# A change to a kernel

A Trainium2 kernel in raw Bass. Each change is traced through the code before it is run; then its result is given, and at the end why.

## The inputs

From the reference program:

~~~python
kernel_name = 'mk_adaln_attn_ffn_d1_seqx_r4_ed4c62'
~~~

The reference program's inputs, by name, type and shape:

~~~text
x: float32 [128, 64, 1024]
itok_B_0_15: int32 [128]
L0_cond_weights: float32 [16, 64, 64]
L0_attn_Wqkv: float32 [1024, 768]
L0_attn_bqkv: float32 [768]
L0_attn_Wo: float32 [256, 1024]
L0_attn_bo: float32 [1024]
L0_cond2_weight: float32 [16, 1024, 1024]
L0_ffn_W: float32 [1024, 1024]
L0_ffn_b: float32 [1024]
L0_ffn_A: float32 [64, 1024]
L0_ffn_B: float32 [1024, 64]
L0_ffn_gate_w: float32 [4, 1024]
L0_ffn_gate_b: float32 [4]
~~~

## The kernel

This version passes the check below. Parts that the changes do not touch are left out, as marked.

~~~python
from contextlib import ExitStack
import concourse.bass as bass
from concourse import mybir
F32, F16, I32 = mybir.dt.float32, mybir.dt.float16, mybir.dt.int32
ALU = mybir.AluOpType
ACT = mybir.ActivationFunctionType
AX = mybir.AxisListType
P = 128
S = 64
T = 1024
K = T // P
DH = 256
NC = 16
R = 64
RANKS = (8, 16, 32, 64)
G4 = len(RANKS)
RG = R + G4
BT = K * S
PT2 = 2 * BT
GR = 2 * PT2
RING = 4
PART = 2
STAGE = 2
UNIT = PART * T
TS = 4
PIECES = ((0, T), (T, T + T // 2), (T + T // 2, 2 * T))
NPC = len(PIECES)
SX = 16.0
SZ = 4.0
SC = 16.0
SW = 256.0
SP = 256.0
SU = 32.0
SO = SZ * SU
SQ = SZ * SC
EXP_SCALE = 1.0 / (SQ * SQ * DH ** 0.5)
MASKED = -1.0e30
B_QK, B_V, B_O, B_F, NBIAS = 0, 4, 6, 14, 22
def wait(eng, sem, i, a, b):
    if isinstance(i, int):
        if a * i + b > 0:
            eng.wait_ge(sem, a * i + b)
    else:
        assert a + b > 0, "the first looped step would wait for nothing: peel it"
        eng.wait_ge(sem, a * i + b)
def build(nc, NB, x_in, ids_in, wc_in, wqkv_in, wo_in, w2_in, w_in, ag_in, bl_in, bias_in, gb_in, out, x1, ws):
    NP = NB // 2
    GA = NP // 2
    IA = GA // 2
    NSL, GB, IB = NP, GA, IA
    assert GA % RING == 0 and NB <= P
    HALF, NLOAD = NB // 2, NC + 1
    UNITS_A, UNITS = NC * TS, NC * TS + K // PART
    assert UNITS_A == NP
    FA = 8 * GA
    ctx = ExitStack()
    with ctx:
        def sb(name, shape, dt):
            return ctx.enter_context(nc.sbuf_tensor(name, shape, dt))
        def sem(name):
            return ctx.enter_context(nc.semaphore(name))
# ... lines 62 to 70 left out
        NQ = 3 * DH
# ... lines 72 to 75 left out
        wo_h = wa[:, o0:o0 + 2 * T].rearrange("p (k n) -> p k n", k=2)
        wo_l = wa[:, o0 + 2 * T:o0 + 4 * T].rearrange("p (k n) -> p k n", k=2)
        ag = sb("ag", [P, K, 2 * RG], F16)
        bl_h = sb("bl_h", [P, T], F16)
        bl_l = sb("bl_l", [P, T], F16)
        xs = sb("xs", [P, 2, K, 2 * P], F16)
        zh_flat = sb("zh", [P, 2 * NQ], F16)
        zl_flat = sb("zl", [P, 2 * NQ], F16)
        zh = zh_flat[:, :].rearrange("p (r n) -> p r n", r=2)
        zl = zl_flat[:, :].rearrange("p (r n) -> p r n", r=2)
        qkh = sb("qkh", [P, 4, P], F16)
        qkl = sb("qkl", [P, 4, P], F16)
        wcf = sb("wcf", [P, 4, 2 * P], F32)
        wch = sb("wch", [P, 2, 2 * P], F16)
        wcl = sb("wcl", [P, 2, 2 * P], F16)
        sm = sb("sm", [P, P], F32)
# ... lines 92 to 94 left out
        pth = sb("pth", [P, P], F16)
        ptl = sb("ptl", [P, P], F16)
        uh = sb("uh", [P, P], F16)
        ul = sb("ul", [P, P], F16)
        oh = sb("oh", [P, 2, 2, 2 * P], F16)
        ol = sb("ol", [P, 2, 2, 2 * P], F16)
        tt = zh_flat[:, 0:8 * P].bitcast(F32).rearrange("p (r m n) -> p r m n", r=2, m=2)
        yf = zl_flat[:, 0:8 * P].bitcast(F32).rearrange("p (r m n) -> p r m n", r=2, m=2)
        y_flat = sb("y", [P, 8 * K * P], F16)
        yhl = y_flat[:, :].rearrange("p (r k n) -> p r k n", r=2, k=K)
        yh, yl = yhl[:, :, :, 0:2 * P], yhl[:, :, :, 2 * P:4 * P]
        gt = sb("gt", [P, RG], F32)
        gs = sb("gs", [P, 2, RG], F32)
        gb = sb("gb", [P, 2, G4], F32)
# ... lines 109 to 122 left out
        bias = sb("bias", [P, NBIAS], F32)
        biasq = sb("biasq", [P, 6], F32)
# ... lines 125 to 129 left out
        def carve(rows_, n):
            taken[0] += n
            assert taken[0] <= 2 * K * P
            return scratch[0:rows_, taken[0] - n:taken[0]]
# ... lines 134 to 153 left out
        E_, CNT, ONE, UPTO, USED = (per_c[:, n:n + 1] for n in range(5))
        START = [per_c[:, 5 + n:6 + n] for n in range(2)]
        VALID = [per_c[:, 7 + n:8 + n] for n in range(2)]
        KEY = [per_c[:, 9 + n:10 + n] for n in range(2)]
        AT = [per_c[:, 11 + n:12 + n] for n in range(2)]
        late = sb("late", [1, 2], F32)
        order = sb("order", [1, NB + NSL + 3 * NLOAD + 2], I32)
        SRC, NEED, COND, STREAM, AFTER = 0, NB, NB + NSL, NB + NSL + NLOAD, NB + NSL + 2 * NLOAD
        BEGIN = AFTER + NLOAD
        S_OWN, S_SLOT, S_COUNT, S_UPTO, S_KEYS, S_ROWKEYS, S_SEGMENTS = 3, 10, 11, 12, 23, 24, 40
        bank = [ctx.enter_context(nc.psum_tensor(f"bank{n}", [P, 512], F32)) for n in range(8)]
        zps = [[bank[0], bank[1]], [bank[2], bank[3]]]
        qkps, chps, wops = bank[4], bank[5], [bank[6], bank[7]]
        c2ps, fps, gps, trps = bank[0:4], [bank[4], bank[5]], bank[6], bank[7]
        mtps = trps[:, 0:P].bitcast(F16)
        s_ids, s_bias, s_gb = sem("ids_loaded"), sem("biases_loaded"), sem("gate_bias_loaded")
        s_x_first = sem("x_of_pair_0_loaded")
        s_unit = [sem(f"weight_unit_{n}_loaded") for n in ("even", "odd")]
        s_wuh, s_wul = sem("unit_piece_hi"), sem("unit_piece_lo")
        s_us = [sem(f"weight_unit_{n}_stored") for n in ("even", "odd")]
        s_pt = [sem(f"condition_part{t}_loaded") for t in range(TS)]
        s_wh, s_wl = sem("weight_hi_made"), sem("weight_lo_made")
        s_cst, s_pm0, s_zero = sem("constants_made"), sem("pool_memsets"), sem("zeros_made")
        s_bq = sem("scaled_biases")
        s_sort, s_sp = sem("sort_step"), sem("sort_products")
        s_order = sem("order_ready")
        s_x, s_slots = [sem("x_even_loaded"), sem("x_odd_loaded")], sem("first_slots_loaded")
        s_st = [sem("x1_even_stored"), sem("x1_odd_stored")]
        s_last = sem("x1_last_stored")
        s_out = [sem("out_even_stored"), sem("out_odd_stored")]
        s_wc = [sem(f"mix{n}_loaded") for n in range(4)]
        s_xh, s_xl = sem("x_hi"), sem("x_lo")
        s_z, s_zh, s_zl = sem("z_done"), sem("z_hi"), sem("z_lo")
        s_wch, s_wcl = sem("mix_hi"), sem("mix_lo")
        s_qk, s_qkh, s_qkl = sem("qk_done"), sem("qk_hi"), sem("qk_lo")
# ... lines 189 to 194 left out
        s_f, s_ft, s_res = sem("out_chunk_done"), sem("residual_biased"), sem("out_chunk_residual")
# ... lines 196 to 210 left out
                               wo_h[:, k, c], wo_l[:, k, c]))
        chunks.append((ag_in.rearrange("p (k n) -> p k n", k=K), late_f[:, 0:K * RG].rearrange("p (k n) -> p k n", k=K),
                       ag[:, :, 0:RG], ag[:, :, RG:2 * RG]))
        chunks.append((bl_in, late_f[:, T:2 * T], bl_h[:, :], bl_l[:, :]))
        NCH = len(chunks)
        s_chunk = [sem(f"chunk{n}_loaded") for n in range(NCH)]
        def unit_halves(q, final):
            if final is not None:
                return [wf[:, h * K * T + final * UNIT:h * K * T + (final + 1) * UNIT] for h in range(2)]
            return [split_w[:, q % 2, h, :] for h in range(2)]
        def group_cols(g, lo=0, n=GR):
            return xr[:, bass.ds((g % RING) * GR + lo, n)]
        def batch_view(i, q, b):
            v = group_cols(2 * i + q // 2, (q % 2) * PT2 + b * BT, BT)
            return v.rearrange("p (k s) -> p k s", k=K)
        def split_view(q, b, half):
            return xs[:, q % 2, :, half * P + b * S:half * P + (b + 1) * S]
        def chunk_view(g, m):
            return group_cols(g).rearrange("p (b k s) -> p b k s", b=4, k=K)[:, :, m, :]
        def group_before(i, u):
            if u == 1:
                return i, 0
            return None if isinstance(i, int) and i == 0 else (i - 1, 1)
        def out_share(q, n, last):
            if last and q >= 2:
                return [] if q == 2 else [2 * n, 2 * n + 1]
            return [4 * (q % 2) + n]
        def x_ready(eng, i, q, phase_b):
            u = (q // 2) % 2
            n = q // 4
            if phase_b and isinstance(i, int) and i == 0 and q < 2:
                eng.wait_ge(s_slots, 64)
            elif phase_b:
                wait(eng, s_x[u], i, 64, 16 * IA + 64 * (n + u))
            elif isinstance(i, int) and i == 0 and q == 0:
                eng.wait_ge(s_x_first, 16)
            else:
                wait(eng, s_x[u], i, 16, 16 * (n + 1))
        block = ctx.enter_context(nc.Block())
        @block.sync
        def _(sp):
            def load_x(i, u):
                sp.dma_start(group_cols(2 * i + u), x_in[bass.ds(2 * i + u, 1), :, :].rearrange("a p n -> (a p) n")
                             ).then_inc(s_x[u], 16)
            def load_mix(i, q):
                n = q % 4
                wait(sp, s_wcl, i, 4, q - 3)
                sp.sem_inc(s_turn_sp, 1)
                for b in range(2):
                    e = sp.value_load(idr_i[0:1, bass.ds(8 * i + 2 * q + b, 1)], min_val=0, max_val=NC - 1)
                    dst = wcf[b * S:(b + 1) * S, n, :].rearrange("p (t d) -> p t d", t=2)[:, :, b * S:(b + 1) * S]
                    src = wc_in[bass.ds(e, 1), :, :, :].rearrange("a c t d -> (a c) t d")
                    sp.dma_start(dst, src).then_inc(s_wc[n], 16)
            def load_chunk(n):
                src, dst, _, _ = chunks[n]
                sp.dma_start(dst, src).then_inc(s_chunk[n], 16)
            def store_x1(i, u):
                wait(sp, s_res, i, 16, 8 * (u + 1))
                sp.sem_inc(s_turn_sp, 1)
                sp.dma_start(x1[bass.ds(4 * (2 * i + u), 4), :, :].rearrange("b p n -> p b n"),
                             group_cols(2 * i + u).rearrange("p (b n) -> p b n", b=4)).then_inc(s_st[u], 16)
            def load_unit(i, q):
                if isinstance(i, int) and 4 * i + q >= UNITS_A:
                    n = 4 * i + q - UNITS_A
                    src = w_in[:, n * UNIT:(n + 1) * UNIT]
                else:
                    src = w2_in[bass.ds(i, 1), :, q * UNIT:(q + 1) * UNIT].rearrange("a p n -> (a p) n")
                sp.dma_start(stage[:, q % 2, :], src).then_inc(s_unit[q % 2], 16)
            def store_unit(i, q):
                dst = ws[bass.ds(i, 1), :, q, :, :].rearrange("a p h n -> (a p) h n")
                sp.dma_start(dst, split_w[:, q % 2, :, :]).then_inc(s_us[q % 2], 16)
            def unit_turn(i, q, load=True):
                wait(sp, s_wul, i, 4 * NPC, NPC * (q - 1))
                sp.sem_inc(s_turn_sp, 1)
                if q < 2:
                    store_unit(i - 1, q + 2)
                else:
                    store_unit(i, q - 2)
                if load:
                    load_unit(i, q)
            def batches(i, u):
                return [sp.value_load(order[0:1, bass.ds(SRC + 4 * (2 * i + u) + b, 1)], min_val=0, max_val=NB - 1)
                        for b in range(4)]
            sp.dma_start(idr_i[:, :], ids_in.to_broadcast([P, NB])).then_inc(s_ids, 16)
            sp.dma_start(idc_i[0:NB, :], ids_in.rearrange("a b -> b a")).then_inc(s_ids, 16)
            sp.dma_start(group_cols(0, 0, PT2), x_in[0, :, 0:PT2]).then_inc(s_x_first, 16)
            for n in range(2):
                load_chunk(n)
            sp.dma_start(bias[:, :], bias_in).then_inc(s_bias, 16)
            for n in range(2, 5):
                load_chunk(n)
            sp.dma_start(group_cols(0, PT2, PT2), x_in[0, :, PT2:GR]).then_inc(s_x[0], 16)
            sp.wait_ge(s_ids, 32)
            sp.wait_ge(s_zero, 1)
            load_chunk(5)
            load_mix(0, 0)
            for n in range(6, K):
                load_chunk(n)
            load_mix(0, 1)
            for n in range(2):
                sp.sem_inc(s_us[n], 16)
            load_unit(0, 0)
            load_x(0, 1)
            load_unit(0, 1)
            for n in range(K, NCH):
# ... lines 316 to 318 left out
            def body(i, first=False, last=False):
                for u in range(2):
                    if not last:
                        wait(sp, s_st[u], i, 16, 0)
                        sp.sem_inc(s_turn_sp, 1)
                        wait(sp, s_x[u], i, 16, 16)
                        sp.sem_inc(s_turn_sp, 1)
                        load_x(i + 1, u)
# ... lines 327 to 353 left out
            def load_slots(i, u, rs):
                for b, r in enumerate(rs):
                    sp.dma_start(group_cols(2 * i + u, b * BT, BT),
                                 x1[bass.ds(r, 1), :, :].rearrange("a p n -> (a p) n")).then_inc(s_x[u], 16)
            def store_out(i, u):
                rs = batches(i, u)
                wait(sp, s_res, i, 16, FA + 8 * (u + 1))
                sp.sem_inc(s_turn_sp, 1)
                for b, r in enumerate(rs):
                    sp.dma_start(out[bass.ds(r, 1), :, :].rearrange("a p n -> (a p) n"),
                                 group_cols(2 * i + u, b * BT, BT)).then_inc(s_out[u], 16)
# ... lines 365 to 371 left out
            def body_b(i, first=False, last=False):
                for u in range(2):
                    if not last:
                        rs = batches(i + 1, u)
                        wait(sp, s_out[u], i, 64, 0)
                        sp.sem_inc(s_turn_sp, 1)
                        wait(sp, s_x[u], i, 64, 16 * IA + 64 * u)
                        sp.sem_inc(s_turn_sp, 1)
                        load_slots(i + 1, u, rs)
                    if u == 1:
                        store_out(i, 0)
                    elif not first:
                        store_out(i - 1, 1)
            body_b(0, first=True)
            with sp.Fori(1, IB - 1) as i:
                body_b(i)
            body_b(IB - 1, last=True)
            store_out(IB - 1, 1)
            for u in range(2):
                sp.wait_ge(s_out[u], 64 * IB)
        @block.gpsimd
        def _(pool):
            pool.memset(ident[:, :], 0.0).then_inc(s_pm0, 1)
            pool.memset(ones[:, :], 1.0).then_inc(s_pm0, 1)
            pool.memset(ONE, 1.0).then_inc(s_pm0, 1)
            pool.iota(cols[:, 0:1], pattern=[[0, 1]], base=0, channel_multiplier=1,
                      allow_small_or_imprecise_dtypes=True).then_inc(s_cst, 1)
            pool.iota(iota_e[:, :], pattern=[[1, NC]], base=0, channel_multiplier=0,
                      allow_small_or_imprecise_dtypes=True).then_inc(s_cst, 1)
            pool.iota(iota_s[:, :], pattern=[[1, NB]], base=0, channel_multiplier=0,
                      allow_small_or_imprecise_dtypes=True).then_inc(s_cst, 1)
            pool.iota(E_, pattern=[[0, 1]], base=0, channel_multiplier=1,
                      allow_small_or_imprecise_dtypes=True).then_inc(s_cst, 1)
            pool.wait_ge(s_pm0, 3)
            pool.affine_select(out=lower[:, :], in_=ones[:, 0:NB], compare_op=ALU.is_gt, fill=0.0, base=0,
# ... lines 407 to 419 left out
            def link(ins):
                done[0] += 1
                ins.then_inc(s_sort, 1)
                pool.wait_ge(s_sort, done[0])
# ... lines 424 to 472 left out
            PACE = 8
# ... lines 474 to 513 left out
        def _(act):
            Copy, Iden = ACT.Copy, ACT.Identity
            def x_hi(i, q, phase_b=False):
                x_ready(act, i, q, phase_b)
                for b in range(2):
                    last = nc.scalar.activation(split_view(q, b, 0), batch_view(i, q, b), Copy, scale=SX)
                last.then_inc(s_xh, 1)
            def mix_hi(i, q):
                wait(act, s_wc[q % 4], i, 32, 32 * (q // 4 + 1))
                wait(act, s_u, i, 4, q - 1)
                nc.scalar.activation(wch[:, q % 2, :], wcf[:, q % 4, :], Copy, scale=SC).then_inc(s_wch, 1)
            def chunk_hi(n):
                _, src, hi, _ = chunks[n]
                act.wait_ge(s_chunk[n], 16)
                nc.scalar.activation(hi, src, Copy, scale=SW).then_inc(s_wh, 1)
            x_hi(0, 0)
            for n in range(K):
                chunk_hi(n)
                if n == 5:
                    mix_hi(0, 0)
                if n == 6:
                    x_hi(0, 1)
            def unit_hi(i, q, pieces, final=None):
                for c in pieces:
                    if c == 0:
                        wait(act, s_unit[q % 2], i, 32, 16 * (q // 2) + 16)
                        if final is None:
                            wait(act, s_us[q % 2], i, 32, 16 * (q // 2))
                    lo, hi = PIECES[c]
                    nc.scalar.activation(unit_halves(q, final)[0][:, lo:hi], stage[:, q % 2, lo:hi], Copy,
                                         scale=SW).then_inc(s_wuh, 1)
            def out_chunks(i, u, ms, phase_b=False):
                n0 = FA if phase_b else 0
                b0 = B_F if phase_b else B_O
                for m in ms:
                    x_ready(act, i, 2 * u + 1, phase_b)
                    split = (NP if phase_b else 0) + 2 * u + 2
                    wait(act, s_xl, i, 4, split)
                    ring = chunk_view(2 * i + u, m)
                    nc.scalar.activation(ring, ring, Iden, bias=bias[:, b0 + m:b0 + m + 1]).then_inc(s_ft, 1)
            def z_hi(i, q):
                wait(act, s_z, i, 4, q + 1)
                for h in range(2):
                    e = nc.scalar.activation(zh[:, q % 2, h * 384:(h + 1) * 384], zps[q % 2][h][:, 0:384], Copy,
                                             scale=SZ / (SX * SW))
                e.then_inc(s_zh, 1)
            def a_step(i, q, last=False):
                u, j = q // 2, q % 2
                before = group_before(i, u)
                def oo(n):
                    if before:
                        out_chunks(*before, out_share(q, n, last))
                    elif n % 2 == 1:
                        chunk_hi(K + 2 * q + n // 2)
                end = last and q == 3
                if end:
                    oo(0)
                else:
                    unit_hi(i, q, (0, 1))
                wait(act, s_qk, i, 4, q + 1)
                for c in range(4):
                    e = nc.scalar.activation(qkh[:, c, :], qkps[:, c * P:(c + 1) * P], Iden, bias=biasq[:, c:c + 1])
                e.then_inc(s_qkh, 1)
                if not end:
                    mix_hi(i, q + 1)
                unit_hi(i, q, (0,) if end else (2,))
                oo(1 if end else 0)
                wait(act, s_sm, i, 4, q + 1)
                nc.scalar.activation(ex[:, :], sm[:, :], ACT.Exp, bias=soft[:, 0:1], scale=-1.0,
                                     accum_out=soft[:, 1:2]).then_inc(s_e, 1)
                if not (last and q >= 2):
                    x_hi(i, q + 2)
                oo(2 if end else 1)
                wait(act, s_t, i, 4, q + 1)
                nc.scalar.copy(pth[:, :], chps[:, 0:P]).then_inc(s_pth, 1)
                if end:
                    unit_hi(i, q, (1,))
                oo(3 if end else 2)
                wait(act, s_u, i, 4, q + 1)
                nc.scalar.activation(uh[:, :], chps[:, 0:P], Copy, scale=SU / (SC * SP)).then_inc(s_uh, 1)
                if end:
                    unit_hi(i, q, (2,))
                else:
                    z_hi(i, q + 1)
                    oo(3)
                wait(act, s_o, i, 4, q + 1)
                for c in range(2):
                    e = nc.scalar.activation(oh[:, u, c, j * P:(j + 1) * P], chps[:, c * P:(c + 1) * P], Iden,
                                             bias=biasq[:, 4 + c:5 + c])
                e.then_inc(s_oh, 1)
            def a_body(i, last=False):
                for q in range(4):
                    a_step(i, q, last)
# ... lines 607 to 617 left out
            def y_set(i, q, t):
                wait(act, s_c2, i, 16, 4 * q + t + 1 + TS)
                wait(act, s_yf, i, 16, 4 * q + t - 1)
                src = c2ps[t][:, :].rearrange("p (m h n) -> p m h n", m=2, h=2)
                nc.scalar.activation(tt[:, t % 2, :, :], src[:, :, 1, :], Copy, scale=1.0 / SW).then_inc(s_tt, 1)
                wait(act, s_yf, i, 16, 4 * q + t + 1)
                nc.scalar.copy(yh[:, q // 2, 2 * t:2 * t + 2, (q % 2) * P:(q % 2 + 1) * P], yf[:, t % 2, :, :]
                               ).then_inc(s_yh, 1)
            def gate_copy(i, q):
                wait(act, s_g, i, 4, q + 1)
                wait(act, s_gs, i, 4, q)
                nc.scalar.copy(gt[:, :], gps[:, RG:2 * RG]).then_inc(s_gt, 1)
            def gate_exp(i, u):
                wait(act, s_dd, i, 2, u + 1)
                nc.scalar.activation(ee[:, :, :], dd[:, :, :], ACT.Exp).then_inc(s_ee, 1)
            def middle_copy(i, u):
                wait(act, s_mt, i, 2, u + 1)
                nc.scalar.copy(mT[:, :], mtps).then_inc(s_mT, 1)
# ... lines 636 to 664 left out
            def b_body(i, first=False, last=False):
                for q in range(4):
                    b_step(i, q, first, last)
# ... lines 668 to 677 left out
        def _(dve):
# ... lines 679 to 684 left out
            def link(ins):
                done[0] += 1
                ins.then_inc(s_sort, 1)
                dve.wait_ge(s_sort, done[0])
            def dve_copy(n, dst, src):
                dve.wait_ge(s_sp, n)
                return v.tensor_copy(dst, src)
# ... lines 692 to 707 left out
            def unit_lo(i, q, pieces, final=None):
                for c in pieces:
                    wait(dve, s_wuh, i, 4 * NPC, NPC * q + c + 1)
                    lo, hi = PIECES[c]
                    high, low = unit_halves(q, final)
                    v.scalar_tensor_tensor(out=low[:, lo:hi], in0=stage[:, q % 2, lo:hi], scalar=SW,
                                           in1=high[:, lo:hi], op0=ALU.mult, op1=ALU.subtract).then_inc(s_wul, 1)
            def x_lo(i, q, b, phase_b=False):
                x_ready(dve, i, q, phase_b)
                wait(dve, s_xh, i, 4, (NP if phase_b else 0) + q + 1)
                e = v.scalar_tensor_tensor(out=split_view(q, b, 1), in0=batch_view(i, q, b), scalar=SX,
                                           in1=split_view(q, b, 0), op0=ALU.mult, op1=ALU.subtract)
                if b == 1:
                    e.then_inc(s_xl, 1)
            def mix_lo(i, q):
                wait(dve, s_wch, i, 4, q + 1)
                v.scalar_tensor_tensor(out=wcl[:, q % 2, :], in0=wcf[:, q % 4, :], scalar=SC, in1=wch[:, q % 2, :],
                                       op0=ALU.mult, op1=ALU.subtract).then_inc(s_wcl, 1)
            def chunk_lo(n):
                _, src, hi, lo = chunks[n]
                dve.wait_ge(s_wh, n + 1)
                v.scalar_tensor_tensor(out=lo, in0=src, scalar=SW, in1=hi, op0=ALU.mult,
                                       op1=ALU.subtract).then_inc(s_wl, 1)
            link(dve_copy(1, CNT, trps[0:NC, 0:1]))
            for b in range(2):
                x_lo(0, 0, b)
            for n in range(K):
                chunk_lo(n)
                if n == 0:
                    link(dve_copy(2, UPTO, trps[0:NC, 0:1]))
                if n == 5:
                    mix_lo(0, 0)
                if n == 6:
                    for b in range(2):
                        x_lo(0, 1, b)
            def residual(i, u, ms, phase_b=False):
                n0 = FA if phase_b else 0
                for m in ms:
                    wait(dve, s_ft, i, 16, n0 + 8 * u + m + 1)
                    wait(dve, s_f, i, 16, n0 + 8 * u + m + 1)
                    ring = chunk_view(2 * i + u, m)
                    if phase_b:
                        cross = fps[m % 2][:, 2 * P:4 * P].rearrange("p (b s) -> p b s", b=4)
                        v.scalar_tensor_tensor(out=ring, in0=cross, scalar=1.0 / (SX * SW), in1=ring,
                                               op0=ALU.mult, op1=ALU.add).then_inc(s_fs, 1)
                        wait(dve, s_fs, i, 16, 8 * u + m + 1)
                    src, scale = (fps, 1.0 / (SX * SW)) if phase_b else (wops, 1.0 / (SO * SW))
                    v.scalar_tensor_tensor(out=ring, in0=src[m % 2][:, 0:2 * P].rearrange("p (b s) -> p b s", b=4),
                                           scalar=scale, in1=ring, op0=ALU.mult, op1=ALU.add).then_inc(s_res, 1)
            def z_lo(i, q):
                wait(dve, s_zh, i, 4, q + 1)
                for h in range(2):
                    c = slice(h * 384, (h + 1) * 384)
                    e = v.scalar_tensor_tensor(out=zl[:, q % 2, c], in0=zps[q % 2][h][:, 0:384],
                                               scalar=SZ / (SX * SW), in1=zh[:, q % 2, c], op0=ALU.mult,
                                               op1=ALU.subtract)
                e.then_inc(s_zl, 1)
            def a_step(i, q, last=False):
                u, j = q // 2, q % 2
                before = group_before(i, u)
                def oo(n):
                    if before:
                        residual(*before, out_share(q, n, last))
                    elif n % 2 == 1:
                        chunk_lo(K + 2 * q + n // 2)
                end = last and q == 3
                if end:
                    oo(0)
                else:
                    unit_lo(i, q, (0, 1))
                wait(dve, s_qkh, i, 4, q + 1)
                for c in range(4):
                    e = v.scalar_tensor_tensor(out=qkl[:, c, :], in0=qkps[:, c * P:(c + 1) * P],
                                               scalar=biasq[:, c:c + 1], in1=qkh[:, c, :], op0=ALU.add,
                                               op1=ALU.subtract)
                e.then_inc(s_qkl, 1)
                if end:
                    unit_lo(i, q, (0,))
                else:
                    mix_lo(i, q + 1)
                oo(1 if end else 0)
                wait(dve, s_s, i, 4, q + 1)
                dve.sem_inc(s_turn_dve, 1)
                v.tensor_tensor_reduce(out=sm[:, :], in0=chps[:, 0:P], in1=mask[:, :], scale=-EXP_SCALE,
                                       scalar=3.0e38, op0=ALU.add, op1=ALU.min,
                                       accum_out=soft[:, 0:1]).then_inc(s_sm, 1)
                wait(dve, s_e, i, 4, q + 1)
                v.reciprocal(soft[:, 2:3], soft[:, 1:2]).then_inc(s_r, 1)
                wait(dve, s_r, i, 4, q + 1)
                v.tensor_scalar(pn[:, :], ex[:, :], soft[:, 2:3], SP, ALU.mult, ALU.mult).then_inc(s_p, 1)
                if not end:
                    unit_lo(i, q, (2,))
                if not (last and q >= 2):
                    x_lo(i, q + 2, 0)
                oo(2 if end else 1)
                wait(dve, s_pth, i, 4, q + 1)
                v.tensor_tensor(ptl[:, :], chps[:, 0:P], pth[:, :], ALU.subtract).then_inc(s_ptl, 1)
                if not (last and q >= 2):
                    x_lo(i, q + 2, 1)
                if end:
                    unit_lo(i, q, (1,))
                oo(3 if end else 2)
                wait(dve, s_uh, i, 4, q + 1)
                v.scalar_tensor_tensor(out=ul[:, :], in0=chps[:, 0:P], scalar=SU / (SC * SP), in1=uh[:, :],
                                       op0=ALU.mult, op1=ALU.subtract).then_inc(s_ul, 1)
                if end:
                    unit_lo(i, q, (2,))
                else:
                    z_lo(i, q + 1)
                    oo(3)
                wait(dve, s_oh, i, 4, q + 1)
                for c in range(2):
                    e = v.scalar_tensor_tensor(out=ol[:, u, c, j * P:(j + 1) * P], in0=chps[:, c * P:(c + 1) * P],
                                               scalar=biasq[:, 4 + c:5 + c], in1=oh[:, u, c, j * P:(j + 1) * P],
                                               op0=ALU.add, op1=ALU.subtract)
                e.then_inc(s_ol, 1)
            def a_body(i, last=False):
                for q in range(4):
                    a_step(i, q, last)
# ... lines 827 to 837 left out
            def y_set(i, q, t):
                wait(dve, s_yl, i, 16, 4 * q + t - 1)
                wait(dve, s_tt, i, 16, 4 * q + t + 1)
                src = c2ps[t][:, :].rearrange("p (m h n) -> p m h n", m=2, h=2)
                v.scalar_tensor_tensor(out=yf[:, t % 2, :, :], in0=src[:, :, 0, :], scalar=1.0 / SW, in1=tt[:, t % 2, :, :],
                                       op0=ALU.mult, op1=ALU.add).then_inc(s_yf, 1)
                wait(dve, s_yh, i, 16, 4 * q + t + 1)
                c = slice((q % 2) * P, (q % 2 + 1) * P)
                v.tensor_tensor(yl[:, q // 2, 2 * t:2 * t + 2, c], yf[:, t % 2, :, :], yh[:, q // 2, 2 * t:2 * t + 2, c],
                                ALU.subtract).then_inc(s_yl, 1)
            def gate_sum(i, q):
                wait(dve, s_gt, i, 4, q + 1)
                v.tensor_tensor(gs[:, q % 2, :], gps[:, 0:RG], gt[:, :], ALU.add).then_inc(s_gs, 1)
            STEPS = 12
            def gating(i, u, part):
                n = [0 if part == 1 else 5]
                def link(ins):
                    n[0] += 1
                    ins.then_inc(s_chain, 1)
                    wait(dve, s_chain, i, 2 * STEPS, u * STEPS + n[0])
# ... lines 858 to 920 left out
            def b_body(i, first=False, last=False):
                for q in range(4):
                    b_step(i, q, first, last)
# ... lines 924 to 934 left out
        def _(pe):
            mm = nc.tensor.matmul
            def three(dst, pairs):
                n = len(pairs)
                for k, (ah, al, bh, bl) in enumerate(pairs):
                    mm(dst, ah, bh, start=(k == 0), stop=False)
                    mm(dst, ah, bl, start=False, stop=False)
                    e = mm(dst, al, bh, start=False, stop=(k == n - 1))
                return e
            def sort_counts():
                pe.wait_ge(s_cst, 9)
                pe.wait_ge(s_sort, S_OWN)
                mm(trps[0:NC, 0:1], own[0:NB, :], ones[0:NB, 0:1], start=True, stop=True).then_inc(s_sp, 1)
            def sort_upto():
                pe.wait_ge(s_sort, S_COUNT)
                mm(trps[0:NC, 0:1], tri[:, NC:2 * NC], CNT, start=True, stop=True).then_inc(s_sp, 1)
            def sort_keys():
                pe.wait_ge(s_sort, S_KEYS)
                mm(trps[0:NC, 0:2 * NC], ones[0:NC, 0:NC], diag[:, :], start=True, stop=True).then_inc(s_sp, 1)
            def sort_rows():
                pe.wait_ge(s_sort, S_SEGMENTS)
                mm(trps[0:1, 0:NB], cols[0:NB, 0:1], hot[0:NB, :], start=True, stop=True)
                for r, by in enumerate(((E_, E_), (None, ONE), START, (ONE, ONE))):
                    dst = trps[0:1, NB + r * NLOAD:NB + (r + 1) * NLOAD]
                    for u in range(2):
                        if by[u] is not None:
                            mm(dst, by[u], load_hot[u], start=(u == 0 or by[0] is None), stop=(u == 1))
                dst = trps[0:1, NB + 4 * NLOAD:NB + 4 * NLOAD + NSL]
                for u in range(2):
                    last = mm(dst, ONE, begun[u], start=(u == 0), stop=(u == 1))
                last.then_inc(s_sp, 1)
            def z_part(i, q, ks, start_up=False):
                if ks[0] == 0:
                    wait(pe, s_xl, i, 4, q + 1)
                    wait(pe, s_zl, i, 4, q - 1)
                for k in ks:
                    if start_up:
                        pe.wait_ge(s_wl, k + 1)
                    a, b = xs[:, q % 2, k, 0:P], xs[:, q % 2, k, P:2 * P]
                    for lhs, rhs in ((a, wq_h), (a, wq_l), (b, wq_h)):
                        for h in range(2):
                            e = mm(zps[q % 2][h][:, 0:384], lhs, rhs[:, k, h * 384:(h + 1) * 384],
                                   start=(k == 0 and lhs is a and rhs is wq_h),
                                   stop=(k == K - 1 and lhs is b))
                if ks[-1] == K - 1:
                    e.then_inc(s_z, 1)
            def out_products(i, u, ms):
                wait(pe, s_ol, i, 4, 2 * u + 2)
                for m in ms:
                    wait(pe, s_res, i, 16, 8 * u + m - 1)
                    c = slice(m * P, (m + 1) * P)
                    three(wops[m % 2][:, 0:2 * P],
                          [(wo_h[:, d, c], wo_l[:, d, c], oh[:, u, d, :], ol[:, u, d, :]) for d in range(2)]
                          ).then_inc(s_f, 1)
            def a_step(i, q, last=False):
                u, j = q // 2, q % 2
                more = not (last and q == 3)
                zz = (lambda *ks: z_part(i, q + 1, ks)) if more else (lambda *ks: None)
                r = q % 2
                before = group_before(i, u)
                def oo(n):
                    if before:
                        out_products(*before, out_share(q, n, last))
                zz(0, 1)
                if not more:
                    oo(0)
                wait(pe, s_zl, i, 4, q + 1)
                wait(pe, s_wcl, i, 4, q + 1)
                for c in range(4):
                    d = slice(c * P, (c + 1) * P)
                    e = three(qkps[:, d], [(zh[:, r, d], zl[:, r, d], wch[:, r, 0:P], wcl[:, r, 0:P])])
                e.then_inc(s_qk, 1)
                if not more:
                    pe.wait_ge(s_z, NP)
                    pe.sem_inc(s_c2, TS - 1)
                zz(2, 3)
                oo(0 if more else 1)
                wait(pe, s_qkl, i, 4, q + 1)
                wait(pe, s_ol, i, 4, q)
                three(chps[:, 0:P], [(qkh[:, c, :], qkl[:, c, :], qkh[:, 2 + c, :], qkl[:, 2 + c, :])
                                     for c in range(2)]).then_inc(s_s, 1)
                zz(4, 5)
                oo(1 if more else 2)
                wait(pe, s_p, i, 4, q + 1)
                nc.tensor.transpose(chps[:, 0:P], pn[:, :], ident[:, :]).then_inc(s_t, 1)
                zz(6)
                oo(2 if more else 3)
                wait(pe, s_ptl, i, 4, q + 1)
                three(chps[:, 0:P], [(wch[:, r, P:2 * P], wcl[:, r, P:2 * P], pth[:, :], ptl[:, :])]).then_inc(s_u, 1)
                zz(7)
                if more:
                    oo(3)
                wait(pe, s_ul, i, 4, q + 1)
                for c in range(2):
                    d = slice(2 * DH + c * P, 2 * DH + (c + 1) * P)
                    e = three(chps[:, c * P:(c + 1) * P], [(zh[:, r, d], zl[:, r, d], uh[:, :], ul[:, :])])
                e.then_inc(s_o, 1)
            def a_body(i, last=False):
                for q in range(4):
                    a_step(i, q, last)
            sort_counts()
            sort_upto()
            z_part(0, 0, range(K), start_up=True)
            sort_keys()
            a_step(0, 0)
            sort_rows()
            a_step(0, 1)
            pe.wait_ge(s_wl, K + 4)
            pe.wait_ge(s_sort, S_SEGMENTS + 1)
            a_step(0, 2)
            a_step(0, 3)
            with pe.Fori(1, IA - 1) as i:
                a_body(i)
            a_body(IA - 1, last=True)
            out_products(IA - 1, 1, range(K))
# ... lines 1050 to 1066 left out
            def gate(i, q):
                u, c = q // 2, slice((q % 2) * P, (q % 2 + 1) * P)
                wait(pe, s_yl, i, 16, 4 * q + 4)
                wait(pe, s_gs, i, 4, q)
                if isinstance(i, int) and i == 0 and q == 0:
                    pe.wait_ge(s_wl, NCH)
                for k in range(K):
                    mm(gps[:, 0:2 * RG], yh[:, u, k, c], ag[:, k, :], start=(k == 0), stop=False)
                for k in range(K):
                    e = mm(gps[:, 0:RG], yl[:, u, k, c], ag[:, k, 0:RG], start=False, stop=(k == K - 1))
                e.then_inc(s_g, 1)
            def transposes(i, u):
                wait(pe, s_m, i, 4, 2 * u + 2)
                for h in range(2):
                    e = nc.tensor.transpose(mtps[:, h * P:(h + 1) * P], mhl[:, h, :], ident16[:, :])
                e.then_inc(s_mt, 1)
            def ffn_main(i, u, m):
                if isinstance(i, int) and i == 0 and u == 0 and m == 0:
                    pe.wait_ge(s_wul, NPC * UNITS)
                wait(pe, s_res, i, 16, FA + 8 * u + m - 1)
                c = slice(m * P, (m + 1) * P)
                for k in range(K):
                    mm(fps[m % 2][:, :], wf_h[:, k, c], yhl[:, u, k, :], start=(k == 0), stop=False)
                for k in range(K):
                    mm(fps[m % 2][:, 0:2 * P], wf_l[:, k, c], yh[:, u, k, :], start=False, stop=False)
            def ffn_lora(i, u, m):
                wait(pe, s_mT, i, 2, u + 1)
                c = slice(m * P, (m + 1) * P)
                dst = fps[m % 2][:, 0:2 * P]
                mm(dst, bl_h[:, c], mT[:, :], start=False, stop=False)
                mm(dst, bl_l[:, c], mT[:, :], start=False, stop=True).then_inc(s_f, 1)
            def ffn(i, u, ms):
                for m in ms:
                    ffn_main(i, u, m)
                    ffn_lora(i, u, m)
# ... lines 1102 to 1118 left out
            def b_body(i, first=False):
                for q in range(4):
                    b_step(i, q, first)
# ... lines 1122 to 1133 left out
def kernel(x, itok_B_0_15, L0_cond_weights, L0_attn_Wqkv, L0_attn_bqkv, L0_attn_Wo, L0_attn_bo, L0_cond2_weight,
# ... lines 1135 to 1140 left out
    NB = x.shape[0]
    def chunked(w):
        return np.ascontiguousarray(w.reshape(-1, P, w.shape[1]).transpose(1, 0, 2).reshape(P, -1))
    wc = a["L0_cond_weights"]
    bias = np.concatenate([a[n].reshape(-1, P).T for n in ("L0_attn_bqkv", "L0_attn_bo", "L0_ffn_b")], axis=1)
# ... lines 1146 to 1161 left out
    args = {n: nc.dram_tensor(n, v.shape, mybir.dt.from_np(v.dtype), kind="ExternalInput").ap()
            for n, v in arrays.items()}
    out = nc.dram_tensor("out", [NB, P, BT], F32, kind="ExternalOutput").ap()
    x1 = nc.dram_tensor("x1", [NB, P, BT], F32, kind="Internal").ap()
    ws = nc.dram_tensor("ws", [NC, P, TS, 2, K * T // TS], mybir.dt.float16, kind="Internal").ap()
# ... lines 1167 to 1171 left out
~~~

## The check

Each version is built for the chip and then run in the instruction-level simulator with its race detector on. The run must end, and the outputs must be finite and agree with the reference within bounds. A version can fail by a data race, a semaphore race, a deadlock, NaN or inf, wrong values, a read of memory that it has not written, or a refusal by the build. The simulator fills memory that was never written with NaN and refuses most reads of bytes that still belong to an earlier tile.

## Change 1, to the kernel above

~~~diff
--- before.py
+++ after.py
@@ -25,6 +25,7 @@
 TS = 4
 PIECES = ((0, T), (T, T + T // 2), (T + T // 2, 2 * T))
 NPC = len(PIECES)
+TAIL = ((0, 4), (4, 6), (6, 8))
 SX = 16.0
 SZ = 4.0
 SC = 16.0
@@ -79,10 +80,10 @@
         bl_h = sb("bl_h", [P, T], F16)
         bl_l = sb("bl_l", [P, T], F16)
         xs = sb("xs", [P, 2, K, 2 * P], F16)
-        zh_flat = sb("zh", [P, 2 * NQ], F16)
-        zl_flat = sb("zl", [P, 2 * NQ], F16)
-        zh = zh_flat[:, :].rearrange("p (r n) -> p r n", r=2)
-        zl = zl_flat[:, :].rearrange("p (r n) -> p r n", r=2)
+        zs_flat = sb("zs", [P, 2 * 2 * 2 * DH], F16)
+        zs = zs_flat[:, :].rearrange("p (r b n) -> p r b n", r=2, b=2)
+        zvh = sb("zvh", [P, 2, DH], F16)
+        zvl = sb("zvl", [P, 2, DH], F16)
         qkh = sb("qkh", [P, 4, P], F16)
         qkl = sb("qkl", [P, 4, P], F16)
         wcf = sb("wcf", [P, 4, 2 * P], F32)
@@ -98,8 +99,8 @@
         ul = sb("ul", [P, P], F16)
         oh = sb("oh", [P, 2, 2, 2 * P], F16)
         ol = sb("ol", [P, 2, 2, 2 * P], F16)
-        tt = zh_flat[:, 0:8 * P].bitcast(F32).rearrange("p (r m n) -> p r m n", r=2, m=2)
-        yf = zl_flat[:, 0:8 * P].bitcast(F32).rearrange("p (r m n) -> p r m n", r=2, m=2)
+        tt = zs_flat[:, 0:8 * P].bitcast(F32).rearrange("p (r m n) -> p r m n", r=2, m=2)
+        yf = zs_flat[:, 8 * P:16 * P].bitcast(F32).rearrange("p (r m n) -> p r m n", r=2, m=2)
         y_flat = sb("y", [P, 8 * K * P], F16)
         yhl = y_flat[:, :].rearrange("p (r k n) -> p r k n", r=2, k=K)
         yh, yl = yhl[:, :, :, 0:2 * P], yhl[:, :, :, 2 * P:4 * P]
@@ -163,6 +164,7 @@
         S_OWN, S_SLOT, S_COUNT, S_UPTO, S_KEYS, S_ROWKEYS, S_SEGMENTS = 3, 10, 11, 12, 23, 24, 40
         bank = [ctx.enter_context(nc.psum_tensor(f"bank{n}", [P, 512], F32)) for n in range(8)]
         zps = [[bank[0], bank[1]], [bank[2], bank[3]]]
+        ZCOLS = ((0, 2 * DH), (2 * DH, 3 * DH))
         qkps, chps, wops = bank[4], bank[5], [bank[6], bank[7]]
         c2ps, fps, gps, trps = bank[0:4], [bank[4], bank[5]], bank[6], bank[7]
         mtps = trps[:, 0:P].bitcast(F16)
@@ -261,6 +263,9 @@
                     dst = wcf[b * S:(b + 1) * S, n, :].rearrange("p (t d) -> p t d", t=2)[:, :, b * S:(b + 1) * S]
                     src = wc_in[bass.ds(e, 1), :, :, :].rearrange("a c t d -> (a c) t d")
                     sp.dma_start(dst, src).then_inc(s_wc[n], 16)
+                    again = wcf[(1 - b) * S:(2 - b) * S, n, b * S:(b + 1) * S]
+                    sp.dma_start(again, wc_in[bass.ds(e, 1), :, 0, :].rearrange("a c d -> (a c) d")
+                                 ).then_inc(s_wc[n], 16)
             def load_chunk(n):
                 src, dst, _, _ = chunks[n]
                 sp.dma_start(dst, src).then_inc(s_chunk[n], 16)
@@ -299,13 +304,13 @@
             sp.dma_start(bias[:, :], bias_in).then_inc(s_bias, 16)
             for n in range(2, 5):
                 load_chunk(n)
-            sp.dma_start(group_cols(0, PT2, PT2), x_in[0, :, PT2:GR]).then_inc(s_x[0], 16)
             sp.wait_ge(s_ids, 32)
             sp.wait_ge(s_zero, 1)
             load_chunk(5)
             load_mix(0, 0)
             for n in range(6, K):
                 load_chunk(n)
+            sp.dma_start(group_cols(0, PT2, PT2), x_in[0, :, PT2:GR]).then_inc(s_x[0], 16)
             load_mix(0, 1)
             for n in range(2):
                 sp.sem_inc(s_us[n], 16)
@@ -386,9 +391,14 @@
             with sp.Fori(1, IB - 1) as i:
                 body_b(i)
             body_b(IB - 1, last=True)
-            store_out(IB - 1, 1)
-            for u in range(2):
-                sp.wait_ge(s_out[u], 64 * IB)
+            rs = batches(IB - 1, 1)
+            for lo, hi in TAIL:
+                sp.wait_ge(s_res, FA + 16 * IB - K + hi)
+                for b, r in enumerate(rs):
+                    sp.dma_start(out[bass.ds(r, 1), :, lo * S:hi * S].rearrange("a p n -> (a p) n"),
+                                 group_cols(GB - 1, b * BT + lo * S, (hi - lo) * S)).then_inc(s_out[1], 16)
+            sp.wait_ge(s_out[0], 64 * IB)
+            sp.wait_ge(s_out[1], 64 * (IB - 1 + len(TAIL)))
         @block.gpsimd
         def _(pool):
             pool.memset(ident[:, :], 0.0).then_inc(s_pm0, 1)
@@ -519,7 +529,7 @@
                     last = nc.scalar.activation(split_view(q, b, 0), batch_view(i, q, b), Copy, scale=SX)
                 last.then_inc(s_xh, 1)
             def mix_hi(i, q):
-                wait(act, s_wc[q % 4], i, 32, 32 * (q // 4 + 1))
+                wait(act, s_wc[q % 4], i, 64, 64 * (q // 4 + 1))
                 wait(act, s_u, i, 4, q - 1)
                 nc.scalar.activation(wch[:, q % 2, :], wcf[:, q % 4, :], Copy, scale=SC).then_inc(s_wch, 1)
             def chunk_hi(n):
@@ -529,10 +539,8 @@
             x_hi(0, 0)
             for n in range(K):
                 chunk_hi(n)
-                if n == 5:
-                    mix_hi(0, 0)
-                if n == 6:
-                    x_hi(0, 1)
+            mix_hi(0, 0)
+            x_hi(0, 1)
             def unit_hi(i, q, pieces, final=None):
                 for c in pieces:
                     if c == 0:
@@ -553,10 +561,12 @@
                     nc.scalar.activation(ring, ring, Iden, bias=bias[:, b0 + m:b0 + m + 1]).then_inc(s_ft, 1)
             def z_hi(i, q):
                 wait(act, s_z, i, 4, q + 1)
-                for h in range(2):
-                    e = nc.scalar.activation(zh[:, q % 2, h * 384:(h + 1) * 384], zps[q % 2][h][:, 0:384], Copy,
-                                             scale=SZ / (SX * SW))
-                e.then_inc(s_zh, 1)
+                for b in range(2):
+                    at = slice(b * S, (b + 1) * S)
+                    nc.scalar.activation(zs[at, q % 2, b, :], zps[q % 2][0][at, :], Copy,
+                                         scale=SZ / (SX * SW)).then_inc(s_zh, 1)
+                nc.scalar.activation(zvh[:, q % 2, :], zps[q % 2][1][:, 0:DH], Copy,
+                                     scale=SZ / (SX * SW)).then_inc(s_zh, 1)
             def a_step(i, q, last=False):
                 u, j = q // 2, q % 2
                 before = group_before(i, u)
@@ -572,8 +582,8 @@
                     unit_hi(i, q, (0, 1))
                 wait(act, s_qk, i, 4, q + 1)
                 for c in range(4):
-                    e = nc.scalar.activation(qkh[:, c, :], qkps[:, c * P:(c + 1) * P], Iden, bias=biasq[:, c:c + 1])
-                e.then_inc(s_qkh, 1)
+                    nc.scalar.activation(qkh[:, c, :], qkps[:, c * P:(c + 1) * P], Iden, bias=biasq[:, c:c + 1]
+                                         ).then_inc(s_qkh, 1)
                 if not end:
                     mix_hi(i, q + 1)
                 unit_hi(i, q, (0,) if end else (2,))
@@ -735,11 +745,9 @@
                 chunk_lo(n)
                 if n == 0:
                     link(dve_copy(2, UPTO, trps[0:NC, 0:1]))
-                if n == 5:
-                    mix_lo(0, 0)
-                if n == 6:
-                    for b in range(2):
-                        x_lo(0, 1, b)
+            mix_lo(0, 0)
+            for b in range(2):
+                x_lo(0, 1, b)
             def residual(i, u, ms, phase_b=False):
                 n0 = FA if phase_b else 0
                 for m in ms:
@@ -755,13 +763,16 @@
                     v.scalar_tensor_tensor(out=ring, in0=src[m % 2][:, 0:2 * P].rearrange("p (b s) -> p b s", b=4),
                                            scalar=scale, in1=ring, op0=ALU.mult, op1=ALU.add).then_inc(s_res, 1)
             def z_lo(i, q):
-                wait(dve, s_zh, i, 4, q + 1)
-                for h in range(2):
-                    c = slice(h * 384, (h + 1) * 384)
-                    e = v.scalar_tensor_tensor(out=zl[:, q % 2, c], in0=zps[q % 2][h][:, 0:384],
-                                               scalar=SZ / (SX * SW), in1=zh[:, q % 2, c], op0=ALU.mult,
-                                               op1=ALU.subtract)
-                e.then_inc(s_zl, 1)
+                for b in range(2):
+                    wait(dve, s_zh, i, 12, 3 * q + b + 1)
+                    at, other = slice(b * S, (b + 1) * S), slice((1 - b) * S, (2 - b) * S)
+                    v.scalar_tensor_tensor(out=zs[other, q % 2, b, :], in0=zps[q % 2][0][at, :],
+                                           scalar=SZ / (SX * SW), in1=zs[at, q % 2, b, :], op0=ALU.mult,
+                                           op1=ALU.subtract).then_inc(s_zl, 1)
+                wait(dve, s_zh, i, 12, 3 * q + 3)
+                v.scalar_tensor_tensor(out=zvl[:, q % 2, :], in0=zps[q % 2][1][:, 0:DH],
+                                       scalar=SZ / (SX * SW), in1=zvh[:, q % 2, :], op0=ALU.mult,
+                                       op1=ALU.subtract).then_inc(s_zl, 1)
             def a_step(i, q, last=False):
                 u, j = q // 2, q % 2
                 before = group_before(i, u)
@@ -775,8 +786,8 @@
                     oo(0)
                 else:
                     unit_lo(i, q, (0, 1))
-                wait(dve, s_qkh, i, 4, q + 1)
                 for c in range(4):
+                    wait(dve, s_qkh, i, 16, 4 * q + c + 1)
                     e = v.scalar_tensor_tensor(out=qkl[:, c, :], in0=qkps[:, c * P:(c + 1) * P],
                                                scalar=biasq[:, c:c + 1], in1=qkh[:, c, :], op0=ALU.add,
                                                op1=ALU.subtract)
@@ -966,20 +977,23 @@
             def z_part(i, q, ks, start_up=False):
                 if ks[0] == 0:
                     wait(pe, s_xl, i, 4, q + 1)
-                    wait(pe, s_zl, i, 4, q - 1)
+                    wait(pe, s_zl, i, 12, 3 * (q - 1))
                 for k in ks:
                     if start_up:
                         pe.wait_ge(s_wl, k + 1)
                     a, b = xs[:, q % 2, k, 0:P], xs[:, q % 2, k, P:2 * P]
                     for lhs, rhs in ((a, wq_h), (a, wq_l), (b, wq_h)):
-                        for h in range(2):
-                            e = mm(zps[q % 2][h][:, 0:384], lhs, rhs[:, k, h * 384:(h + 1) * 384],
+                        for h, (lo, hi) in enumerate(ZCOLS):
+                            e = mm(zps[q % 2][h][:, 0:hi - lo], lhs, rhs[:, k, lo:hi],
                                    start=(k == 0 and lhs is a and rhs is wq_h),
                                    stop=(k == K - 1 and lhs is b))
                 if ks[-1] == K - 1:
                     e.then_inc(s_z, 1)
             def out_products(i, u, ms):
                 wait(pe, s_ol, i, 4, 2 * u + 2)
+                if isinstance(i, int) and i == 0 and u == 0 and 0 in ms:
+                    pe.wait_ge(s_wl, K + 4)
+                    pe.wait_ge(s_sort, S_SEGMENTS + 1)
                 for m in ms:
                     wait(pe, s_res, i, 16, 8 * u + m - 1)
                     c = slice(m * P, (m + 1) * P)
@@ -998,11 +1012,14 @@
                 zz(0, 1)
                 if not more:
                     oo(0)
-                wait(pe, s_zl, i, 4, q + 1)
                 wait(pe, s_wcl, i, 4, q + 1)
-                for c in range(4):
-                    d = slice(c * P, (c + 1) * P)
-                    e = three(qkps[:, d], [(zh[:, r, d], zl[:, r, d], wch[:, r, 0:P], wcl[:, r, 0:P])])
+                for b in range(2):
+                    wait(pe, s_zl, i, 12, 3 * q + b + 1)
+                    at = slice(b * S, (b + 1) * S)
+                    for c in range(4):
+                        dst, z_c = qkps[:, c * P + b * S:c * P + (b + 1) * S], zs[:, r, b, c * P:(c + 1) * P]
+                        mm(dst, z_c, wch[:, r, at], start=True, stop=False)
+                        e = mm(dst, z_c, wcl[:, r, at], start=False, stop=True)
                 e.then_inc(s_qk, 1)
                 if not more:
                     pe.wait_ge(s_z, NP)
@@ -1025,9 +1042,10 @@
                 if more:
                     oo(3)
                 wait(pe, s_ul, i, 4, q + 1)
+                wait(pe, s_zl, i, 12, 3 * q + 3)
                 for c in range(2):
-                    d = slice(2 * DH + c * P, 2 * DH + (c + 1) * P)
-                    e = three(chps[:, c * P:(c + 1) * P], [(zh[:, r, d], zl[:, r, d], uh[:, :], ul[:, :])])
+                    d = slice(c * P, (c + 1) * P)
+                    e = three(chps[:, d], [(zvh[:, r, d], zvl[:, r, d], uh[:, :], ul[:, :])])
                 e.then_inc(s_o, 1)
             def a_body(i, last=False):
                 for q in range(4):
@@ -1039,8 +1057,6 @@
             a_step(0, 0)
             sort_rows()
             a_step(0, 1)
-            pe.wait_ge(s_wl, K + 4)
-            pe.wait_ge(s_sort, S_SEGMENTS + 1)
             a_step(0, 2)
             a_step(0, 3)
             with pe.Fori(1, IA - 1) as i:
~~~

### Trace

1. The hunks, in order.
 - `TAIL` is added, for the split final store.
 - `zh`/`zl` become `zs` [P, r2, b2, 512] plus `zvh`, `zvl`. `tt` and `yf` now alias the two halves of `zs_flat`.
 - `ZCOLS` makes the z banks 512 and 256 columns wide.
 - `load_mix` gains an `again` DMA per batch on `s_wc[n]`.
 - The second x load of pair 1 moves behind chunk 7.
 - The last store splits in three on `s_out[1]`.
 - `mix_hi` waits in 64s. The start-up order of `mix_*` and `x_*(0, 1)` moves on ACT and DVE.
 - `s_zh` and `s_zl` count 3 per pair, and `s_qkh` counts 4.
 - PE's qk products are rewritten.
 - The `s_wl`/`s_sort` waits move into `out_products`.

2. Space: the old `zh` and `zl` took 2·1536·2 = 6144 bytes. The new buffers take 4096 + 1024 + 1024 = 6144. `yf` uses columns 1024 to 2047 of 2048, so it is in bounds.

3. Does the stacked product give the old value? For b=0, ACT writes high rows to `zs[0:64, r, 0, :]`. DVE writes low rows to `zs[64:128, r, 0, :]`. `again` puts mix 0 into `wcf[64:128, n, 0:64]`, and the first DMA puts it into rows 0:64 of the same columns. Contracting 128 rows gives (high + low)·mix. The second matmul adds `wcl`, so it also includes the low-by-low term. b=1 is the mirror case. The t=1 columns 128:256 keep their block-diagonal zeros, since `again` touches only columns 0:128. The u product is therefore unchanged, and the values hold.

4. Do the mix DMAs overlap or count wrongly? The regions (rows b, cols b), (rows 1-b, cols b) and their mirrors are disjoint. The zero fill precedes them through `sp.wait_ge(s_zero, 1)`. There are four DMAs of 16, so 64 per round. For i=0, q=0 the wait is 64. For q+1=4 at i=0 it is 128, slot 0's second round. Reloading waits on `s_wcl` for q-3, which follows ACT's full 64 wait, so two rounds never share an unfinished count. This is consistent with the Trainium skill's DMA page on waiting for full counts.

5. PSUM accumulation in bank 4: each (b, c) does `start=True`, then `start=False, stop=True`, into its own 64 columns. A later start clears written bits over the bank, not data, and each group is finished by then. Only one group is open at a time. The z bank has N=512 fp32, exactly one bank.

6. The z counts. First trip: DVE waits `s_zh` 1, 2, 3, and PE waits `s_zl` 1, 2 for qk and 3 before o. In a middle trip, i=1, q=2, DVE waits 12+7, 8, 9 and PE 19, 20, 21. On the last trip, q=3, PE waits 12i+12. `z_part(i, q)` waits 12i+3(q-1), all three of `z_lo(q-2)`, before refilling the banks. With i looped, q=1 gives 12, satisfying the assertion. The first two parts correctly have no wait.

7. Is `zs` overwritten while PE reads it? `z_hi(q+1)` uses the r of q-1. ACT has passed `s_qk` for q, and PE's matmuls complete in order, so qk(q-1) is done. DVE is behind `s_qkh` of q, which carries the same fact. `zvh` is guarded by ACT's earlier `s_o` wait, and `zvl` by DVE's `s_oh`.

8. Are the `tt`/`yf` aliases safe? ACT passed `s_qk` of the last pair before phase B, and that increment follows PE's waits on both stacked low halves. `tt` covers r=0 and `yf` r=1; both have their last reads behind that point. V columns are now outside the aliases. The left-out lines `cond_set` and `load_condition` are not judged.

9. `z_lo` operands: one PSUM input and one SBUF input, both on the same 64 partitions, with an output at the other half. Only one input is in SBUF, so the two-SBUF-input hang rule does not apply. ACT reads rows 64:128 of the bank while DVE reads rows 0:64. These are different quadrants, which the PSUM page calls clean. ACT's third instruction is on another bank.

10. Does the new `s_qkh` count let two engines into bank 4? ACT increments after c=0, and DVE then reads columns 0:128 while ACT may read 128:256 on all partitions. Both accesses are reads, and PE does not refill bank 4 until it has passed `s_qkl`. No byte is written by one and touched by the other: `qkh[:, c, :]` is complete before DVE reads it, and its neighbours are disjoint. The PSUM page, however, warns that silicon reports ACT-read with DVE-read on one bank and quadrant as a collision. There is no write/read hazard in data terms, but the risk stays open as a bank conflict.

11. Moved PE waits: the first `out_products(0, 0, [0])` comes in `a_step(0, 2)` at `oo(0)`, where `0 in ms` is true. It waits for the wo chunks (K+4) and for the sort row to be copied from bank 7. Before it, step 2 touches only banks 0 to 5. The producers sit in DVE and ACT steps 0 and 1, so no cycle arises.

12. Start-up: ACT and DVE both do all eight chunks, then the mix, then `x_*(0, 1)`. SP issues chunks 5 to 7, `load_mix(0, 0)` and the x load without waiting on those consumers. `z_part(0, 0)` needs only `x_lo(0, 0)` and chunks 0 to 7. No deadlock.

13. Final store: `s_res` thresholds are FA+16·IB-8+4, +6 and +8. Residuals run in ascending m, as the `8 * u + m + 1` waits require. Columns lo·64 to hi·64 match the chunk view, and later residuals write other columns. Twelve DMAs give 192, so `s_out[1]` ends at 64·(IB-1)+192, which is the count waited for.

14. Weighing: values, counts, aliases and orders close. The riskiest new access is DVE's read of `qkps` beside ACT's. For data, `wait(dve, s_qkh, i, 16, 4 * q + c + 1)` closes it. As a bank conflict between two reads it remains the one doubt, and a possible B. The forecast is a pass with that reservation.

Verdict before the run: it passes the check (chance of passing: 60 in 100).

### Result

The version failed with a data race.

~~~text
PsumBankConflict: PSUM bank conflict (core 0): DVE READ(bank4) and the earlier Activation READ(bank4) both use PSUM bank 4, partitions 0-31, and nothing orders them: the earlier instruction is Activation instruction #24 and engine DVE is only synchronized with Activation instructions through #21.
Prior Instruction I-3590 : ACT Activation out=[dt.float16@qkh_set+384:[[512, 128], [1, 128]]] in=[dt.float32@bank4_set+384:[[512, 128], [1, 128]], dt.float32@biasq_set+3:[[6, 128], [1, 1]], 1, 0] func=ActivationFunctionType.Identity  update:S[qk_hi]++1
Current Instruction I-5099 : DVE TensorScalarPtr wait:S[qk_hi]>=1 out=[dt.float16@qkl_set:[[512, 128], [1, 128]]] in=[dt.float32@bank4_set:[[512, 128], [1, 128]], dt.float32@biasq_set:[[6, 128], [1, 1]], dt.float16@qkh_set:[[512, 128], [1, 128]]] op0=AluOpType.add reverse0=False op1=AluOpType.subtract reverse1=False apply_transpose=False is_tensor_scalar_addr=False is_scalar_tensor_tensor=True is_tensor_tensor_scan=False negate_second_output=False 
~~~

## Trying a fix

Step 10 left this conflict open: DVE's bank4 read, freed by `S[qk_hi]>=1`, is ordered through Activation instruction #21 (c=0), not #24, the read at `bank4_set+384`. The repair holds DVE's first read until all four ACT reads finish: threshold 4 * q + 4.

~~~diff
--- before.py
+++ after.py
@@ -787,6 +787,6 @@
                 else:
                     unit_lo(i, q, (0, 1))
+                wait(dve, s_qkh, i, 16, 4 * q + 4)
                 for c in range(4):
-                    wait(dve, s_qkh, i, 16, 4 * q + c + 1)
                     e = v.scalar_tensor_tensor(out=qkl[:, c, :], in0=qkps[:, c * P:(c + 1) * P],
                                                scalar=biasq[:, c:c + 1], in1=qkh[:, c, :], op0=ALU.add,
~~~

ACT makes four increments per pair, so 4 * q + 4 is reached only after its fourth read of bank 4. ACT returns there only after PE has passed `s_qkl`, so no pair of reads stays unordered. No ACT copy waits for DVE in between, hence no cycle. The staggered z reads use different quadrants and need no change. The remaining risk is a second fault in left-out phase B lines around the aliases. Chance of passing: 83 in 100.

The patched version passed the check.

The run confirms that one wait for all four ACT copies removes the conflict, and no second fault shows; the patched version was not run on a chip. The patch cures the fault with no more order than one shared bank needs. It gives up the overlap of DVE's low parts with ACT's later copies, so the four `s_qkh` increments now serve as a single signal. The rest of the change stays.

## Why change 1 failed

The rule that decides the case is the one on the Trainium skill's PSUM page: two different engines must not access one bank × quadrant at the same time, reads against reads included. Before the change, `e.then_inc(s_qkh, 1)` after ACT's loop and `wait(dve, s_qkh, i, 4, q + 1)` before DVE's loop kept the two apart.

The fault would be one on a chip too (not run): where such reads overlap, the page reports status 1004 and mostly wrong data for the readers.

The trace in hindsight. Step 10 reached the exact place and then misjudged it. It wrote "There is no write/read hazard in data terms", recalled the PSUM page's warning, and left the matter as a risk. Step 14 then ranked it as "the one doubt" and forecast a pass, as if a conflict of two reads might not count.

Step 14's "values, counts, aliases and orders close" is therefore false of the orders. Its claim that `wait(dve, s_qkh, i, 16, 4 * q + c + 1)` closes the access holds for the bytes only, as its "For data" says; for the bank, that line lets DVE start while ACT still reads.

To carry over. When a change lets a second engine start before the first has finished its PSUM accesses, as by splitting one semaphore increment over several reads, check bank and quadrant for every pair left unordered, reads against reads included. Disjoint columns or a lack of writes do not make it safe to share a bank × quadrant at the same time.
